# A change to a kernel

A Trainium2 kernel in raw Bass. Each change is traced through the code before it is run; then its result is given, and at the end why.

## The inputs

From the reference program:

~~~python
kernel_name = 'mk_macaron_d1_jaxref_r8_6c8691'
~~~

The reference program's inputs, by name, type and shape:

~~~text
L0_attn_x: float32 [2, 1024, 128]
L0_attn_Wq: float32 [128, 128]
L0_attn_Wk: float32 [128, 128]
L0_attn_Wv: float32 [128, 128]
L0_attn_Wo: float32 [128, 128]
L0_ffn_Wqkv: float32 [6, 128, 3072]
L0_ffn_q_scale: float32 [6, 64]
L0_ffn_k_scale: float32 [6, 64]
L0_ffn_Wo: float32 [6, 1024, 128]
L0_ffn_ln_g: float32 [6, 128]
L0_ffn_ln_b: float32 [6, 128]
L0_ffn_W1: float32 [6, 128, 682]
L0_ffn_b1: float32 [6, 682]
L0_ffn_W2: float32 [6, 341, 128]
L0_ffn_b2: float32 [6, 128]
~~~

## The kernel

This version passes the check below. Parts that the changes do not touch are left out, as marked.

~~~python
from contextlib import ExitStack
import numpy as np
import concourse.bass as bass
from concourse import mybir
FP32 = mybir.dt.float32
BF16 = mybir.dt.bfloat16
INT32 = mybir.dt.int32
ALU = mybir.AluOpType
ACT = mybir.ActivationFunctionType
AX_X = mybir.AxisListType.X
P = 128
BATCH, SEQ, DIM = 2, 1024, 128
DEPTH, HEADS, DHEAD = 6, 16, 64
WINDOW = 32
INNER = HEADS * DHEAD
FF = int(DIM * 4 * 2 / 3)
FFB = [P, P, FF - 2 * P]
TILES = BATCH * SEQ // P
PAIRS = TILES // 2
TPB = SEQ // P
PADDED = WINDOW + SEQ
KEYS = 64 + WINDOW
QUAD = 4 * KEYS
BODIES = DEPTH * PAIRS
MASKED = -1.0e30
RSQRT_MAGIC = float(0x5F3759DF)
# ... lines 27 to 33 stand in the diff
REST = [x for x in TURN if "*" in x]
SKIPPED = len(TURN) - len(FIRST_TURN)
def job(n, name):
    if isinstance(n, int) and n == 0:
        return FIRST_TURN.index(name)
    if isinstance(n, int) and n == BODIES:
        return len(TURN) * BODIES - SKIPPED + REST.index(name)
    return n * len(TURN) + (TURN.index(name) - SKIPPED)
def bank_of(n, name):
    if isinstance(n, int):
        return 5 + job(n, name) % 3
    return 5 + (TURN.index(name) - SKIPPED) % 3
assert len(TURN) % 3 == 0
def of_tile_before(s, name):
    return "B" + name if s else "A*" + name
def wait(eng, sem, value):
    if not (isinstance(value, int) and value <= 0):
        eng.wait_ge(sem, value)
def known(eng, value):
    return value if isinstance(value, int) else eng.snap(value)
def pair_column(n):
    p = n % PAIRS
    return p * (2 * P) + p // (PAIRS // 2) * WINDOW + WINDOW
# ... lines 57 to 63 left out
def spread(ap, shape):
    return ap.unsqueeze(2).broadcast_to(shape)
class Rsqrt:
# ... lines 67 to 70 left out
    def step(self):
        e, k = self.eng, self.k
        if k:
            e.wait_ge(self.done, self.count + k)
        if k == 0:
            i = e.tensor_scalar(self.xc, self.x, 1e-24, None, ALU.max)
        elif k == 1:
            i = e.tensor_scalar(self.y.bitcast(INT32), self.xc.bitcast(INT32), -0.5, RSQRT_MAGIC, ALU.mult, ALU.add)
        elif k % 3 == 2:
            i = e.scalar_tensor_tensor(self.a, self.y, -0.5, self.y, ALU.mult, ALU.mult)
        elif k % 3 == 0:
            i = e.tensor_tensor(self.b, self.a, self.xc, ALU.mult)
        else:
            i = e.scalar_tensor_tensor(self.y, self.b, 1.5, self.y, ALU.add, ALU.mult)
        i.then_inc(self.done, 1)
        self.k += 1
    def rest(self):
        while self.k < STEPS:
            self.step()
def layernorm_to_columns(nc, base, xT, ident, psum, name):
    with ExitStack() as ctx:
        sb = lambda n, s: ctx.enter_context(nc.sbuf_tensor(f"{name}_{n}", s, FP32))
        sem = lambda n: ctx.enter_context(nc.semaphore(f"{name}_{n}"))
# ... lines 94 to 96 left out
        stats, newton, normed, turned, evacuated = (sem(x) for x in ("stats", "newton", "normed", "turned", "evacuated"))
        block = ctx.enter_context(nc.Block())
        @block.vector
        def _(dve):
            full = [P, TILES, DIM]
            dve.tensor_reduce(mean[:], base[:], AX_X, ALU.add).then_inc(stats, 1)
            dve.wait_ge(stats, 1)
            dve.tensor_scalar(mean[:], mean[:], -1.0 / DIM, None, ALU.mult).then_inc(stats, 1)
            dve.wait_ge(stats, 2)
            dve.tensor_tensor(centred[:], base[:], spread(mean[:], full), ALU.add).then_inc(stats, 1)
            dve.wait_ge(stats, 3)
            dve.tensor_tensor(square[:], centred[:], centred[:], ALU.mult).then_inc(stats, 1)
            dve.wait_ge(stats, 4)
            dve.tensor_reduce(var[:], square[:], AX_X, ALU.add).then_inc(stats, 1)
            dve.wait_ge(stats, 5)
            dve.tensor_scalar(var[:], var[:], 1.0 / DIM, 1e-5, ALU.mult, ALU.add).then_inc(stats, 1)
            dve.wait_ge(stats, 6)
            Rsqrt(dve, newton, 0, var[:], varc[:], rstd[:], ta[:], tb[:]).rest()
            dve.wait_ge(newton, STEPS)
            dve.tensor_tensor(centred[:], centred[:], spread(rstd[:], full), ALU.mult).then_inc(normed, 1)
        @block.tensor
        def _(pe):
            pe.wait_ge(normed, 1)
            for t in range(TILES):
                last = nc.tensor.transpose(psum[:, t // 4, t % 4 * P:(t % 4 + 1) * P], centred[:, t, :], ident[:])
                if t % 4 == 3:
                    last.then_inc(turned, 1)
        @block.scalar
        def _(act):
            for g in range(TILES // 4):
                act.wait_ge(turned, g + 1)
                c = pair_column(2 * g)
                nc.scalar.activation(xT[:, c:c + 4 * P], psum[:, g, :], ACT.Copy).then_inc(evacuated, 1)
def add_half_of_columns(nc, base, xT, ident, psum, name):
    with ExitStack() as ctx:
        sem = lambda n: ctx.enter_context(nc.semaphore(f"{name}_{n}"))
        turned, added = sem("turned"), sem("added")
        block = ctx.enter_context(nc.Block())
        @block.tensor
        def _(pe):
            for t in range(TILES):
                c = pair_column(t // 2) + t % 2 * P
                last = nc.tensor.transpose(psum[:, t // 4, t % 4 * P:(t % 4 + 1) * P], xT[:, c:c + P], ident[:])
                if t % 4 == 3:
                    last.then_inc(turned, 1)
        @block.vector
        def _(dve):
            for g in range(TILES // 4):
                dve.wait_ge(turned, g + 1)
                tiles = base[:, 4 * g:4 * g + 4, :].rearrange("p t d -> p (t d)")
                dve.scalar_tensor_tensor(tiles, psum[:, g, :], 0.5, tiles, ALU.mult, ALU.add).then_inc(added, 1)
def stack(nc, dram, const, xT, psum, name):
# ... lines 149 to 151 left out
    with ctx:
        def sb(n, shape, dt=FP32):
            return ctx.enter_context(nc.sbuf_tensor(f"{name}_{n}", shape, dt))
        def sem(n):
            return ctx.enter_context(nc.semaphore(f"{name}_{n}"))
        w_qkv = sb("w_qkv", [P, 3 * INNER])
        w_o = sb("w_o", [P, INNER // P, DIM])
# ... lines 159 to 162 left out
        x1T = sb("x1T", [P, BATCH * PADDED])
        xs = sb("xs", [P, 2, P])
        turn_tables = sb("turn_tables", [P, 2, 4 * DHEAD])
# ... lines 166 to 168 left out
        rnorm = sb("rnorm", [P, 2 * HEADS])
        na, nb = sb("na", [P, 2 * HEADS]), sb("nb", [P, 2 * HEADS])
        straight = sb("straight", [P, 4, 512])
        crossed = sb("crossed", [P, 4, 512])
        qk = sb("qk", [P, 4, 512])
# ... lines 174 to 182 left out
        oT = sb("oT", [P, 8, 2 * P])
        y1 = sb("y1", [P, 2 * P])
        xs2 = sb("xs2", [P, 2 * P])
        x_tok = sb("x_tok", [P, 2, P])
        lmean, lvar, lvarc, rstd, la, lb = (sb(x, [P, 2]) for x in ("lmean", "lvar", "lvarc", "rstd", "la", "lb"))
        xc_tok = sb("xc_tok", [P, 2, P])
        lsq = sb("lsq", [P, 2, P])
        xn_tok = sb("xn_tok", [P, 2, P])
        xnT = sb("xnT", [P, 2 * P])
        up = sb("up", [P, 3, 2 * P])
# ... lines 193 to 206 stand in the diff
        def s_bank(q):
            return psum[:, 3 + q % 2, 0:QUAD]
        @block.sync
        def _(sp):
            def load_half(l, half):
                if not (isinstance(l, int) and l == 0):
                    sp.wait_ge(proj_full, known(sp, 6 * TILES * l - 3 + 3 * half))
                view = lambda ap: ap.rearrange("p (t h n) -> p t h n", t=3, h=2)[:, :, half, :]
                sp.dma_start(view(w_qkv[:]), view(dram["Wqkv"][bass.ds(l, 1), :, :].rearrange("o p n -> (o p) n"))).then_inc(loaded[half], 16)
            def load_scales(l):
                wait(sp, tables_done, known(sp, TILES * l))
                sp.dma_start(qk_scales[:], dram["qk_scales"][bass.ds(l, 1), :, :].rearrange("o p n -> p (o n)")).then_inc(scales_loaded, 16)
            def load_wo(l):
                if not (isinstance(l, int) and l == 0):
                    wait(sp, tr_full, known(sp, job(PAIRS * l, "A*WO") + 1))
                sp.dma_start(w_o[:], dram["Wo"][bass.ds(l, 1), :, :].rearrange("o (j p) n -> p (o j) n", p=P)).then_inc(wo_loaded, 16)
            def load_ffn(l):
                wait(sp, x2_done, known(sp, PAIRS * l))
                sp.dma_start(w_1[:], dram["W1"][bass.ds(l, 1), :, :].rearrange("o p n -> p (o n)")).then_inc(ffn_loaded, 16)
                sp.dma_start(w_2[:, 0:2, :], dram["W2"][bass.ds(l, 1), 0:2 * P, :].rearrange("o (j p) n -> p (o j) n", p=P)).then_inc(ffn_loaded, 16)
                sp.dma_start(w_2[0:FFB[2], 2, :], dram["W2"][bass.ds(l, 1), 2 * P:FF, :].rearrange("o p n -> p (o n)")).then_inc(ffn_loaded, 16)
                sp.dma_start(ffn_cols[:], dram["ffn_cols"][bass.ds(l, 1), :, :].rearrange("o p n -> p (o n)")).then_inc(ffn_loaded, 16)
            def move_v(n, s):
                wait(sp, v_evac, 2 * (2 * n + s) + 2)
                now, before = v_tok[:, s, :], v_tok[:, 1 - s, :]
                sp.dma_start(v_win[0:WINDOW, s, 0, :], before[P - WINDOW:P, :]).then_inc(v_moved, 16)
                sp.dma_start(v_win[WINDOW:KEYS, s, 0, :], now[0:64, :]).then_inc(v_moved, 16)
                sp.dma_start(v_win[:, s, 1, :], now[WINDOW:P, :]).then_inc(v_moved, 16)
            def layer(l, first, last):
# ... lines 236 to 242 left out
                with sp.Fori(1, PAIRS - 1) as p:
                    move_v(n + p, 0)
                    move_v(n + p, 1)
                move_v(n + PAIRS - 1, 0)
                if not last:
# ... lines 248 to 250 left out
                move_v(n + PAIRS - 1, 1)
# ... lines 252 to 258 left out
            with sp.Fori(1, DEPTH - 1) as l:
                layer(l, False, False)
            layer(DEPTH - 1, False, True)
        @block.tensor
        def _(pe):
            def project(i, par, c):
                if c == 0:
# ... lines 266 to 272 stand in the diff
                if what == "q":
                    pe.wait_ge(loaded[half], i // TILES * 16 + 16)
                nc.tensor.matmul(psum[:, c % 3, :], xs[:, par, :], w_qkv[:, at:at + 512],
                                 start=True, stop=True).then_inc(proj_full, 1)
            def scores(n, s, q):
                i, par = (2 * n + s, s) if q < 2 else (2 * n + s - 1, 1 - s)
                wait(pe, exp_done, 4 * i + q - 1)
                if q == 0:
                    pe.wait_ge(tr_evac, job(n, "AB"[s] + "KT0") + 1)
                    wait(pe, kprev_done, i)
                if q == 2:
                    pe.wait_ge(tr_evac, job(n, of_tile_before(s, "KT1")) + 1)
                mask = masks[:, bass.ds(n % (TPB // 2) * QUAD, QUAD)] if par == 0 else masks[:, QUAD:2 * QUAD]
                nc.tensor.matmul(s_bank(q), ident16[:], mask, start=True, stop=False, skip_group_check=True)
                for pr in range(2):
                    for b in range(2):
                        last = nc.tensor.matmul(
                            s_bank(q)[64 * b:64 * b + 64, pr * 2 * KEYS:(pr + 1) * 2 * KEYS],
                            qT[:, 2 * q + pr, 64 * b:64 * b + 64], kT[:, par, 2 * q + pr, :, 64 * b:64 * b + KEYS],
                            start=False, stop=True, skip_group_check=True)
                last.then_inc(s_full, 1)
            def tenant(n, name):
                wait(pe, tr_evac, job(n, name) - 2)
                return psum[:, bank_of(n, name), :]
            def turn_qk(n, s, what, half):
# ... lines 298 to 304 stand in the diff
            def turn_probs(n, s, q):
                bank = tenant(n, of_tile_before(s, f"PT{q}"))
                pe.wait_ge(probs_normed, 4 * (2 * n + s - 1) + q + 1)
                for h in range(4):
                    last = nc.tensor.transpose(bank[0:KEYS, h * P:(h + 1) * P], probs_n[:, q, h * KEYS:(h + 1) * KEYS], ident[:])
                last.then_inc(tr_full, 1)
            def times_v(n, s, half):
                bank = tenant(n, of_tile_before(s, f"OT{half}"))
                pe.wait_ge(tr_evac, job(n, of_tile_before(s, f"PT{2 * half + 1}")) + 1)
                if half == 0:
                    pe.wait_ge(v_moved, 48 * (2 * n + s))
                for pr in range(4):
                    for b in range(2):
                        for h2 in range(2):
                            h = 8 * half + 2 * pr + h2
                            last = nc.tensor.matmul(
                                bank[64 * h2:64 * h2 + 64, pr * P + 64 * b:pr * P + 64 * b + 64],
                                v_win[:, 1 - s, b, h * DHEAD:(h + 1) * DHEAD],
# ... lines 323 to 335 stand in the diff
                for t in range(2):
                    last = nc.tensor.transpose(bank[:, t * P:(t + 1) * P], xs2[:, t * P:(t + 1) * P], ident[:])
                last.then_inc(tr_full, 1)
            def ffn_columns(n):
                bank = tenant(n, "B*XN")
                pe.wait_ge(xn_done, n)
                for t in range(2):
                    last = nc.tensor.transpose(bank[:, t * P:(t + 1) * P], xn_tok[:, t, :], ident[:])
                last.then_inc(tr_full, 1)
            def ffn_up(n, j):
                bank = tenant(n, f"B*H{j}")
                if j == 0:
                    pe.wait_ge(tr_evac, job(n, "B*XN") + 1)
                    pe.wait_ge(ffn_loaded, (n - 1) // PAIRS * 64 + 64)
                m = FFB[j]
                nc.tensor.matmul(bank[0:m, 0:2 * P], w_1[:, j * P:j * P + m], xnT[:], start=True, stop=True, skip_group_check=True)
                nc.tensor.matmul(bank[0:m, 2 * P:4 * P], w_1[:, FF + j * P:FF + j * P + m], xnT[:],
                                 start=True, stop=True, skip_group_check=True).then_inc(tr_full, 1)
            def ffn_down(n):
                bank = tenant(n, "B*FO")
                pe.wait_ge(hidden_done, 3 * n)
                for j, m in enumerate(FFB):
                    last = nc.tensor.matmul(bank[:, 0:2 * P], w_2[0:m, j, :], hidden[0:m, j, :], start=(j == 0), stop=(j == 2))
                last.then_inc(tr_full, 1)
            def turn(n):
                first = isinstance(n, int) and n == 0
                for s in range(2):
                    i = 2 * n + s
                    before = not (first and s == 0)
                    ffn = not first and s == 1
                    project(i, s, 0)
                    project(i, s, 1)
                    if before:
# ... lines 369 to 371 left out
                    if ffn:
                        ffn_tokens(n)
                    if before:
                        turn_probs(n, s, 0)
                        turn_probs(n, s, 1)
                        scores(n, s, 2)
                        times_v(n, s, 0)
# ... lines 379 to 384 stand in the diff
                    if ffn:
                        ffn_columns(n)
                    if s == 0:
                        if before:
                            turn_probs(n, s, 2)
                            turn_probs(n, s, 3)
# ... lines 391 to 408 stand in the diff
            over_turns(pe, turn)
            turn_qk(BODIES, 0, "QT", 1)
            turn_qk(BODIES, 0, "KT", 1)
            turn_probs(BODIES, 0, 0)
            turn_probs(BODIES, 0, 1)
            scores(BODIES, 0, 2)
            times_v(BODIES, 0, 0)
            scores(BODIES, 0, 3)
# ... lines 417 to 423 stand in the diff
                ffn_up(BODIES, j)
            ffn_down(BODIES)
        @block.scalar
        def _(act):
            def evac(n, name):
                act.wait_ge(tr_full, job(n, name) + 1)
                return psum[:, bank_of(n, name), :]
            def evac_q(n, s, half):
                bank = evac(n, "AB"[s] + "QT0" if half == 0 else of_tile_before(s, "QT1"))
                wait(act, s_full, 4 * (2 * n + s - 1 - half) + 2 * half + 2)
                nc.scalar.activation(qT[:, 4 * half:4 * half + 4, :], bank.rearrange("p (j t) -> p j t", j=4),
                                     ACT.Copy, scale=8.0).then_inc(tr_evac, 1)
            def evac_k(n, s, half):
                bank, par = (evac(n, "AB"[s] + "KT0"), s) if half == 0 else (evac(n, of_tile_before(s, "KT1")), 1 - s)
                bank = bank.rearrange("p (j t) -> p j t", j=4)
                act.wait_ge(zeroed, 2)
                for h2 in range(2):
                    r = slice(64 * h2, 64 * h2 + 64)
                    last = nc.scalar.activation(kT[r, par, 4 * half:4 * half + 4, h2, WINDOW:], bank[r], ACT.Copy)
                last.then_inc(tr_evac, 1)
            def evac_v(i, par, half):
                act.wait_ge(proj_full, 6 * i + 3 * half + 3)
                wait(act, v_moved, 48 * i)
                nc.scalar.activation(v_tok[:, par, 512 * half:512 * half + 512], psum[:, 2, :], ACT.Copy).then_inc(v_evac, 1)
            def square(i, c):
                act.wait_ge(proj_full, 6 * i + c + c // 2 + 1)
                wait(act, norm2_done, 4 * (i - 1) + c + 1)
                nc.scalar.activation(squares[:, c, :], psum[:, c % 2, :], ACT.Square).then_inc(squared, 1)
            def exps(i, q):
                act.wait_ge(max_done, 4 * i + q + 1)
                wait(act, probs_normed, 4 * (i - 1) + q + 1)
                for h in range(4):
                    at, one = slice(h * KEYS, (h + 1) * KEYS), slice(4 * q + h, 4 * q + h + 1)
                    last = nc.scalar.activation(probs[:, q, at], s_bank(q)[:, at], ACT.Exp, bias=neg_top[:, one], accum_out=total[:, one])
                last.then_inc(exp_done, 1)
            def evac_p(n, s, q):
                bank = evac(n, of_tile_before(s, f"PT{q}"))
                nc.scalar.activation(pT[:, q, :], bank[0:KEYS, :], ACT.Copy).then_inc(tr_evac, 1)
            def evac_o(n, s, half):
                bank = evac(n, of_tile_before(s, f"OT{half}"))
                nc.scalar.activation(oT[:, 4 * half:4 * half + 4, (1 - s) * P:(2 - s) * P], bank.rearrange("p (j t) -> p j t", j=4),
                                     ACT.Copy).then_inc(tr_evac, 1)
            def evac_wo(n):
                bank = evac(n, "A*WO")
                wait(act, x1_done, n - 1)
                nc.scalar.activation(y1[:], bank[:, 0:2 * P], ACT.Copy).then_inc(tr_evac, 1)
            def evac_ffn_tokens(n):
                bank = evac(n, "B*XT")
                nc.scalar.activation(x_tok[:], bank[:, 0:2 * P].rearrange("p (t d) -> p t d", t=2), ACT.Copy).then_inc(tr_evac, 1)
            def evac_ffn_columns(n):
                bank = evac(n, "B*XN")
                act.wait_ge(ffn_loaded, (n - 1) // PAIRS * 64 + 64)
                nc.scalar.activation(xnT[:], bank[:, 0:2 * P], ACT.Identity, bias=ffn_cols[:, 1:2], scale=ffn_cols[:, 0:1]).then_inc(tr_evac, 1)
            def evac_up(n, j):
                m = FFB[j]
                bank = evac(n, f"B*H{j}")
                wait(act, hidden_done, 3 * (n - 1))
                nc.scalar.activation(gate[0:m, j, :], bank[0:m, 2 * P:4 * P], ACT.Gelu, bias=ffn_cols[0:m, 5 + j:6 + j])
                nc.scalar.activation(up[0:m, j, :], bank[0:m, 0:2 * P], ACT.Identity, bias=ffn_cols[0:m, 2 + j:3 + j]).then_inc(tr_evac, 1)
            def evac_down(n):
                bank = evac(n, "B*FO")
                wait(act, x2_done, n - 1)
                nc.scalar.activation(y2[:], bank[:, 0:2 * P], ACT.Identity, bias=ffn_cols[:, 8:9]).then_inc(tr_evac, 1)
            def turn(n):
                first = isinstance(n, int) and n == 0
                for s in range(2):
                    i = 2 * n + s
                    before = not (first and s == 0)
                    ffn = not first and s == 1
# ... lines 493 to 496 left out
                    if before:
# ... lines 498 to 500 left out
                    if ffn:
                        evac_ffn_tokens(n)
                    if before:
# ... lines 504 to 508 left out
                    if before:
# ... lines 510 to 514 left out
                    if s == 0:
                        if before:
                            evac_p(n, s, 2)
                            evac_p(n, s, 3)
                        exps(i, 0)
                        if before:
                            evac_o(n, s, 1)
                            evac_wo(n)
# ... lines 523 to 536 stand in the diff
            over_turns(act, turn)
            exps(2 * BODIES - 1, 1)
            evac_q(BODIES, 0, 1)
            evac_k(BODIES, 0, 1)
            evac_p(BODIES, 0, 0)
            evac_p(BODIES, 0, 1)
            exps(2 * BODIES - 1, 2)
# ... lines 544 to 551 left out
            for j in range(3):
                evac_up(BODIES, j)
            evac_down(BODIES)
        @block.vector
        def _(dve):
            def shift(n, s):
                c = pair_column(n) + s * P
                dve.tensor_scalar(xs[0:64, s, :], xT[0:64, bass.ds(c, P)], 1.0, None, ALU.mult)
                dve.tensor_scalar(xs[64:P, s, :], xT[64:P, bass.ds(c - 1, P)], 1.0, None, ALU.mult).then_inc(xs_done, 1)
            def top_of(i, q):
                dve.wait_ge(s_full, 4 * i + q + 1)
                dve.tensor_reduce(neg_top[:, 4 * q:4 * q + 4], heads4(s_bank(q)), AX_X, ALU.max, negate=True).then_inc(max_done, 1)
            def invert_sum(i, q):
                dve.wait_ge(exp_done, 4 * i + q + 1)
                wait(dve, probs_normed, 4 * (i - 1) + q + 1)
                dve.reciprocal(rtotal[:, 4 * q:4 * q + 4], total[:, 4 * q:4 * q + 4]).then_inc(rec_done, 1)
            def rotate(i, par, c, between=lambda count: None):
                bank = psum[:, c % 2, :].rearrange("p (h d) -> p h d", d=DHEAD)
                t = turn_tables[:, par, :].rearrange("p (f d) -> p f d", f=4)
                cos, sin = t[:, 2 * (c % 2), :], t[:, 2 * (c % 2) + 1, :]
# ... lines 572 to 578 stand in the diff
                dve.tensor_tensor(straight_c, bank, cos.unsqueeze(1).broadcast_to([P, 8, DHEAD]), ALU.mult)
                between(1)
                for lo, hi in ((0, hd), (hd, 0)):
                    x = dve.tensor_tensor(crossed_c[:, :, lo:lo + hd], bank[:, :, hi:hi + hd],
                                          sin[:, lo:lo + hd].unsqueeze(1).broadcast_to([P, 8, hd]), ALU.mult)
                x.then_inc(rotary_done, 1)
                between(1)
                wait(dve, newton, STEPS * (2 * (i - 1) + c // 2 + 1))
                dve.tensor_reduce(norm2[:, 8 * c:8 * c + 8], squares[:, c, :].rearrange("p (h d) -> p h d", d=DHEAD),
                                  AX_X, ALU.add).then_inc(norm2_done, 1)
            def norms(i, half):
# ... lines 590 to 604 stand in the diff
            def layernorm(n, step):
                full = [P, 2, P]
                if step == 0:
                    dve.wait_ge(tr_evac, job(n, "B*XT") + 1)
                    x = dve.tensor_reduce(lmean[:], x_tok[:], AX_X, ALU.add)
                else:
                    dve.wait_ge(ln_done, 6 * (n - 1) + step)
                if step == 1:
                    x = dve.tensor_scalar(lmean[:], lmean[:], -1.0 / DIM, None, ALU.mult)
                if step == 2:
                    x = dve.tensor_tensor(xc_tok[:], x_tok[:], spread(lmean[:], full), ALU.add)
                if step == 3:
                    x = dve.tensor_tensor(lsq[:], xc_tok[:], xc_tok[:], ALU.mult)
                if step == 4:
                    x = dve.tensor_reduce(lvar[:], lsq[:], AX_X, ALU.add)
                if step == 5:
                    x = dve.tensor_scalar(lvar[:], lvar[:], 1.0 / DIM, 1e-5, ALU.mult, ALU.add)
                x.then_inc(ln_done, 1)
            def layernorm_rsqrt(n):
                dve.wait_ge(ln_done, 6 * n)
                return Rsqrt(dve, ln_newton, STEPS * (n - 1), lvar[:], lvarc[:], rstd[:], la[:], lb[:])
            def layernorm_apply(n):
                dve.wait_ge(ln_newton, STEPS * n)
                dve.tensor_tensor(xn_tok[:], xc_tok[:], spread(rstd[:], [P, 2, P]), ALU.mult).then_inc(xn_done, 1)
            def gated(n, j):
                m = FFB[j]
                dve.wait_ge(tr_evac, job(n, f"B*H{j}") + 1)
                dve.tensor_tensor(hidden[0:m, j, :], up[0:m, j, :], gate[0:m, j, :], ALU.mult).then_inc(hidden_done, 1)
            def ffn_residual(n):
                c = pair_column(n - 1)
                dve.wait_ge(tr_evac, job(n, "B*FO") + 1)
                dve.tensor_tensor(xT[:, bass.ds(c, 2 * P)], y2[:], x1T[:, bass.ds(c, 2 * P)], ALU.add).then_inc(x2_done, 1)
            def turn(n):
                first = isinstance(n, int) and n == 0
                last = isinstance(n, int) and n == BODIES - 1
                for s in range(2):
                    i = 2 * n + s
                    before = not (first and s == 0)
                    ffn = not first and s == 1
                    if ffn:
                        attention_residual(n)
                    rotate(i, s, 0)
                    if not (last and s == 1):
                        shift(n + s, 1 - s)
                    if before:
                        invert_sum(i - 1, 1)
                    rotate(i, s, 1)
                    roots = norms(i, 0)
                    roots.step()
                    if before:
                        previous_keys(n, s)
                        roots.step()
                        top_of(i - 1, 2)
                    for step in range(6):
                        roots.step()
                        if ffn:
                            layernorm(n, step)
                    if before:
                        top_of(i - 1, 3)
                    root = layernorm_rsqrt(n) if ffn else None
                    def root_steps(count):
                        for _ in range(count if ffn else 0):
                            root.step()
# ... lines 668 to 677 stand in the diff
                    root_steps(STEPS - root.k if ffn else 0)
                    if ffn:
# ... lines 680 to 698 stand in the diff
            dve.memset(v_tok[:], 0.0).then_inc(zeroed, 1)
            dve.memset(norm2[:], 1.0).then_inc(zeroed, 1)
            dve.memset(x1T[:], 0.0).then_inc(zeroed, 1)
            dve.wait_ge(zeroed, 4)
            shift(0, 0)
            over_turns(dve, turn)
            end = 2 * BODIES - 1
            invert_sum(end, 1)
            top_of(end, 2)
# ... lines 708 to 713 stand in the diff
            layernorm_rsqrt(BODIES).rest()
            layernorm_apply(BODIES)
            for j in range(3):
                gated(BODIES, j)
            ffn_residual(BODIES)
        @block.gpsimd
        def _(pool):
            def fold(i, n, s):
                pool.wait_ge(scales_loaded, i // TILES * 16 + 16)
                wait(pool, norm2_done, 4 * (i - 1))
                at = (n % (TPB // 2) * 2 + s) * (4 * DHEAD)
                pool.tensor_tensor(turn_tables[:, s, :], tables[:, bass.ds(at, 4 * DHEAD)], qk_scales[:], ALU.mult).then_inc(tables_done, 1)
            def normalise(i, q):
                pool.wait_ge(rec_done, 4 * i + q + 1)
                pool.tensor_tensor(heads4(probs_n[:, q, :]), heads4(probs[:, q, :]),
                                   spread(rtotal[:, 4 * q:4 * q + 4], [P, 4, KEYS]), ALU.mult).then_inc(probs_normed, 1)
# ... lines 730 to 742 stand in the diff
                for s in range(2):
                    i = 2 * n + s
                    before = not (first and s == 0)
                    add(i, 0)
# ... lines 747 to 764 stand in the diff
            normalise(2 * BODIES - 1, 1)
            normalise(2 * BODIES - 1, 2)
            normalise(2 * BODIES - 1, 3)
def window_attention(nc, dram, const, base, xT, psum):
    ident, ident16, masks = const["ident"], const["ident16"], const["masks"]
    HD = DIM // HEADS
    BLOCKS = 2 * TILES
    ctx = ExitStack()
    with ctx:
        def sb(n, shape, dt=FP32):
            return ctx.enter_context(nc.sbuf_tensor(f"wa_{n}", shape, dt))
        def sem(n):
            return ctx.enter_context(nc.semaphore(f"wa_{n}"))
# ... lines 778 to 791 left out
        oT = sb("oT", [P, P])
        loaded, kv_full, kv_evac, q_spread = sem("loaded"), sem("kv_full"), sem("kv_evac"), sem("q_spread")
        s_full, max_done, exp_done = sem("s_full"), sem("max_done"), sem("exp_done")
        rec_done, probs_normed = sem("rec_done"), sem("probs_normed")
        p_turned, p_evac, o_full, o_evac = sem("p_turned"), sem("p_evac"), sem("o_full"), sem("o_evac")
        o_turned, oT_evac, y_full, y_added = sem("o_turned"), sem("oT_evac"), sem("y_full"), sem("y_added")
        k_zeroed = sem("k_zeroed")
# ... lines 799 to 803 left out
        def _(sp):
# ... lines 805 to 807 left out
        def _(pe):
            pe.wait_ge(loaded, 32)
            for g in range(GROUPS):
                if g >= 8:
                    pe.wait_ge(kv_evac, g - 7)
                if g < 8:
                    c = pair_column(2 * (g % 4))
                    nc.tensor.matmul(psum[:, g % 8, :], w[:, g // 4, :], xT[:, c:c + 4 * P], start=True, stop=True).then_inc(kv_full, 1)
                else:
                    for j in range(4):
                        b = 4 * (g - 8) + j
                        c = pair_column(b // 4) + b % 4 * 64 - WINDOW
                        last = nc.tensor.matmul(psum[0:KEYS, g % 8, j * P:(j + 1) * P], xT[:, c:c + KEYS], w[:, 2, :],
                                                start=True, stop=True, skip_group_check=True)
                    last.then_inc(kv_full, 1)
            pe.wait_ge(kv_evac, GROUPS)
            def scores(t, s, q):
                wait(pe, exp_done, 4 * t + q - 1)
                pe.wait_ge(q_spread, t + 1)
                mask = masks[:, bass.ds(t // 2 % (TPB // 2) * QUAD, QUAD)] if s == 0 else masks[:, QUAD:2 * QUAD]
                nc.tensor.matmul(s_bank(q), ident16[:], mask, start=True, stop=False, skip_group_check=True)
                for h in range(4):
                    for b in range(2):
                        last = nc.tensor.matmul(s_bank(q)[64 * b:64 * b + 64, h * KEYS:(h + 1) * KEYS],
                                                q_heads[:, s, 4 * q + h, 64 * b:64 * b + 64],
                                                k_tile[:, s, 64 * b:64 * b + KEYS], start=False, stop=True, skip_group_check=True)
                last.then_inc(s_full, 1)
            def turn_probs(t, q):
                wait(pe, p_evac, 4 * t + q - 1)
                pe.wait_ge(probs_normed, 4 * t + q + 1)
                for h in range(4):
                    last = nc.tensor.transpose(psum[0:KEYS, 2 + q % 2, h * P:(h + 1) * P], probs_n[:, q, h * KEYS:(h + 1) * KEYS], ident[:])
                last.then_inc(p_turned, 1)
            def tile(t, s):
# ... lines 842 to 848 left out
                wait(pe, o_evac, t)
                pe.wait_ge(p_evac, 4 * t + 4)
                for h in range(HEADS):
                    for b in range(2):
                        last = nc.tensor.matmul(psum[64 * b:64 * b + 64, 4, h * HD:(h + 1) * HD],
# ... lines 854 to 856 left out
                last.then_inc(o_full, 1)
                pe.wait_ge(o_evac, t + 1)
                wait(pe, oT_evac, t)
                nc.tensor.transpose(psum[:, 5, 0:P], o_tok[:], ident[:]).then_inc(o_turned, 1)
# ... lines 861 to 869 left out
        def _(act):
# ... lines 871 to 880 left out
            def exps(t, q):
                act.wait_ge(max_done, 4 * t + q + 1)
                wait(act, probs_normed, 4 * (t - 1) + q + 1)
                for h in range(4):
                    at, one = slice(h * KEYS, (h + 1) * KEYS), slice(4 * q + h, 4 * q + h + 1)
                    last = nc.scalar.activation(probs[:, q, at], s_bank(q)[:, at], ACT.Exp, bias=neg_top[:, one], accum_out=total[:, one])
# ... lines 887 to 907 left out
        def _(dve):
            dve.memset(kTall[:], 0.0).then_inc(k_zeroed, 1)
            def top_of(t, q):
                dve.wait_ge(s_full, 4 * t + q + 1)
                dve.tensor_reduce(neg_top[:, 4 * q:4 * q + 4], heads4(s_bank(q)), AX_X, ALU.max, negate=True).then_inc(max_done, 1)
# ... lines 913 to 932 left out
        def _(pool):
# ... lines 934 to 960 left out
def macaron(nc, dram, out):
    ctx = ExitStack()
    with ctx:
        def sb(n, shape, dt=FP32):
            return ctx.enter_context(nc.sbuf_tensor(n, shape, dt))
        base = sb("base", [P, TILES, DIM])
        xT = sb("xT", [P, BATCH * PADDED])
# ... lines 968 to 972 left out
        psum = ctx.enter_context(nc.psum_tensor("psum", [P, 8, 512], FP32))
        with ExitStack() as load:
# ... lines 975 to 978 left out
            def _(sp):
# ... lines 980 to 984 left out
            def _(dve):
# ... lines 986 to 995 left out
        with ExitStack() as store:
# ... lines 997 to 999 left out
            def _(sp):
                sp.dma_start(out.rearrange("t p d -> p t d"), base[:]).then_inc(stored, 16)
                sp.wait_ge(stored, 16)
def rotary_constants():
    f = np.float32
    half = np.arange(0, DHEAD, 2, dtype=f)
# ... lines 1006 to 1011 left out
    scale = (base_scale[None, :].astype(f) ** power[:, None].astype(f)).astype(f)
    scale = np.concatenate([scale, scale], -1)
# ... lines 1014 to 1058 left out
~~~

## The check

Each version is built for the chip and then run in the instruction-level simulator with its race detector on. The run must end, and the outputs must be finite and agree with the reference within bounds. A version can fail by a data race, a semaphore race, a deadlock, NaN or inf, wrong values, a read of memory that it has not written, or a refusal by the build. The simulator fills memory that was never written with NaN and refuses most reads of bytes that still belong to an earlier tile.

## Change 1, to the kernel above

~~~diff
--- before.py
+++ after.py
@@ -27,7 +27,7 @@
 STEPS = 11
 CHUNKS = ["q0", "k0", "v0", "q1", "k1", "v1"]
 TURN_A = ["*QT1", "*KT1", "*PT0", "*PT1", "*OT0", "QT0", "KT0", "*PT2", "*PT3", "*OT1", "*WO"]
-TURN_B = ["QT1", "KT1", "*XT", "PT0", "PT1", "OT0", "QT0", "KT0", "*XN", "*H0", "*H1", "PT2", "PT3", "*H2",
+TURN_B = ["QT1", "KT1", "*XT", "PT0", "PT1", "OT0", "QT0", "KT0", "*XN", "*H0", "*H1", "*H2", "PT2", "PT3",
           "OT1", "*FO"]
 TURN = ["A" + x for x in TURN_A] + ["B" + x for x in TURN_B]
 FIRST_TURN = [x for x in TURN if "*" not in x]
@@ -193,14 +193,15 @@
         gate = sb("gate", [P, 3, 2 * P])
         hidden = sb("hidden", [P, 3, 2 * P])
         y2 = sb("y2", [P, 2 * P])
-        proj_full, s_full, tr_full = sem("proj_full"), sem("s_full"), sem("tr_full")
+        proj_full, s_full, tr_full, wo_begun = sem("proj_full"), sem("s_full"), sem("tr_full"), sem("wo_begun")
         tr_evac, v_evac, squared, exp_done = sem("tr_evac"), sem("v_evac"), sem("squared"), sem("exp_done")
         zeroed = sem("zeroed")
         xs_done, max_done, rec_done = (sem(x) for x in ("xs_done", "max_done", "rec_done"))
-        rotary_done, norm2_done, newton = sem("rotary_done"), sem("norm2_done"), sem("newton")
+        rotary_done, norm2_done, newton, k_normed = sem("rotary_done"), sem("norm2_done"), sem("newton"), sem("k_normed")
+        x1_begun = sem("x1_begun")
         kprev_done, x1_done, xs2_done, ln_done, xn_done = (sem(x) for x in ("kprev_done", "x1_done", "xs2_done", "ln_done", "xn_done"))
         hidden_done, x2_done, ln_newton = sem("hidden_done"), sem("x2_done"), sem("ln_newton")
-        tables_done, probs_normed, qk_added, qk_normed = (sem(x) for x in ("tables_done", "probs_normed", "qk_added", "qk_normed"))
+        tables_done, probs_normed, qk_added, q_normed = (sem(x) for x in ("tables_done", "probs_normed", "qk_added", "q_normed"))
         loaded = [sem("first_heads_loaded"), sem("last_heads_loaded")]
         scales_loaded, wo_loaded, ffn_loaded, v_moved = (sem(x) for x in ("scales_loaded", "wo_loaded", "ffn_loaded", "v_moved"))
         block = ctx.enter_context(nc.Block())
@@ -266,7 +267,9 @@
                     pe.wait_ge(xs_done, i + 1)
                 what, half = CHUNKS[c][0], int(CHUNKS[c][1])
                 at = {"q": 0, "k": INNER, "v": 2 * INNER}[what] + 512 * half
-                if what == "v":
+                if c == 5 and par == 0 and not (isinstance(i, int) and i == 0):
+                    pe.wait_ge(x1_begun, i // 2)
+                elif what == "v":
                     wait(pe, v_evac, 2 * i + half)
                 else:
                     wait(pe, norm2_done, 4 * i + 2 * half + c % 3 - 1)
@@ -298,7 +301,7 @@
                 name, i = ("AB"[s] + what + "0", 2 * n + s) if half == 0 else (of_tile_before(s, what + "1"), 2 * n + s - 1)
                 bank = tenant(n, name)
                 c = 2 * half + "QK".index(what[0])
-                pe.wait_ge(qk_normed, 4 * i + c + 1)
+                pe.wait_ge(q_normed if what[0] == "Q" else k_normed, 2 * i + half + 1)
                 for j in range(4):
                     last = nc.tensor.transpose(bank[:, j * P:(j + 1) * P], qk[:, c, j * P:(j + 1) * P], ident[:])
                 last.then_inc(tr_full, 1)
@@ -323,13 +326,18 @@
                                 pT[:, h // 4, h % 4 * P + 64 * b:h % 4 * P + 64 * b + 64],
                                 start=True, stop=True, skip_group_check=True)
                 last.then_inc(tr_full, 1)
-            def times_wo(n):
-                bank = tenant(n, "A*WO")
-                pe.wait_ge(tr_evac, job(n, "A*OT1") + 1)
-                pe.wait_ge(wo_loaded, (n - 1) // PAIRS * 16 + 16)
-                for j in range(8):
-                    last = nc.tensor.matmul(bank[:, 0:2 * P], w_o[:, j, :], oT[:, j, :], start=(j == 0), stop=(j == 7))
-                last.then_inc(tr_full, 1)
+            def times_wo(n, half):
+                if half == 0:
+                    pe.wait_ge(v_evac, 4 * BODIES if isinstance(n, int) and n == BODIES else 4 * n + 1)
+                    pe.wait_ge(tr_evac, job(n, "A*OT0") + 1)
+                    pe.wait_ge(wo_loaded, (n - 1) // PAIRS * 16 + 16)
+                    bank = psum[:, 2, :]
+                else:
+                    bank = tenant(n, "A*WO")
+                    pe.wait_ge(tr_evac, job(n, "A*OT1") + 1)
+                for j in range(4 * half, 4 * half + 4):
+                    last = nc.tensor.matmul(bank[:, 0:2 * P], w_o[:, j, :], oT[:, j, :], start=(j % 4 == 0), stop=(j % 4 == 3))
+                last.then_inc(tr_full if half else wo_begun, 1)
             def ffn_tokens(n):
                 bank = tenant(n, "B*XT")
                 pe.wait_ge(xs2_done, n)
@@ -379,6 +387,8 @@
                         scores(n, s, 3)
                     project(i, s, 3)
                     project(i, s, 4)
+                    if s == 0 and before:
+                        times_wo(n, 0)
                     turn_qk(n, s, "QT", 0)
                     turn_qk(n, s, "KT", 0)
                     project(i, s, 5)
@@ -391,18 +401,17 @@
                         scores(n, s, 0)
                         if before:
                             times_v(n, s, 1)
-                            times_wo(n)
                         scores(n, s, 1)
+                        if before:
+                            times_wo(n, 1)
                     else:
                         scores(n, s, 0)
                         if ffn:
-                            ffn_up(n, 0)
-                            ffn_up(n, 1)
+                            for j in range(3):
+                                ffn_up(n, j)
+                        scores(n, s, 1)
                         turn_probs(n, s, 2)
                         turn_probs(n, s, 3)
-                        if ffn:
-                            ffn_up(n, 2)
-                        scores(n, s, 1)
                         times_v(n, s, 1)
                         if ffn:
                             ffn_down(n)
@@ -417,7 +426,8 @@
             turn_probs(BODIES, 0, 2)
             turn_probs(BODIES, 0, 3)
             times_v(BODIES, 0, 1)
-            times_wo(BODIES)
+            times_wo(BODIES, 0)
+            times_wo(BODIES, 1)
             ffn_tokens(BODIES)
             ffn_columns(BODIES)
             for j in range(3):
@@ -523,14 +533,11 @@
                     else:
                         if ffn:
                             evac_ffn_columns(n)
+                            for j in range(3):
+                                evac_up(n, j)
                         exps(i, 0)
-                        if ffn:
-                            evac_up(n, 0)
-                            evac_up(n, 1)
                         evac_p(n, s, 2)
                         evac_p(n, s, 3)
-                        if ffn:
-                            evac_up(n, 2)
                         evac_o(n, s, 1)
                         if ffn:
                             evac_down(n)
@@ -572,7 +579,7 @@
                 dve.wait_ge(squared, 4 * i + c + 1)
                 if c == 0:
                     dve.wait_ge(tables_done, i + 1)
-                wait(dve, qk_normed, 4 * (i - 1) + c + 1)
+                wait(dve, (q_normed, k_normed)[c % 2], 2 * (i - 1) + c // 2 + 1)
                 straight_c = straight[:, c, :].rearrange("p (h d) -> p h d", d=DHEAD)
                 crossed_c = crossed[:, c, :].rearrange("p (h d) -> p h d", d=DHEAD)
                 hd = DHEAD // 2
@@ -590,15 +597,27 @@
                 dve.wait_ge(norm2_done, 4 * i + 2 * half + 2)
                 at = slice(HEADS * half, HEADS * half + HEADS)
                 return Rsqrt(dve, newton, STEPS * (2 * i + half), norm2[:, at], norm2c[:, at], rnorm[:, at], na[:, at], nb[:, at])
+            def scale_k(i, half):
+                c = 2 * half + 1
+                dve.wait_ge(newton, STEPS * (2 * i + half + 1))
+                dve.wait_ge(qk_added, 4 * i + c + 1)
+                dve.tensor_tensor(qk[:, c, :].rearrange("p (h d) -> p h d", d=DHEAD),
+                                  straight[:, c, :].rearrange("p (h d) -> p h d", d=DHEAD),
+                                  spread(rnorm[:, 8 * c:8 * c + 8], [P, 8, DHEAD]), ALU.mult).then_inc(k_normed, 1)
             def previous_keys(n, s):
                 dve.wait_ge(tr_evac, job(n, of_tile_before(s, "KT1")) + 1)
                 keep = 1.0 if s == 1 else inside[:, bass.ds(n % (TPB // 2), 1)]
                 dve.tensor_scalar(kT[:, s, :, :, 0:WINDOW].rearrange("p j h t -> p (j h) t"),
                                   kT[:, 1 - s, :, :, P:P + WINDOW].rearrange("p j h t -> p (j h) t"), keep, None, ALU.mult).then_inc(kprev_done, 1)
+            def begin_residual(n):
+                c = pair_column(n - 1)
+                dve.wait_ge(wo_begun, n)
+                dve.tensor_tensor(x1T[:, bass.ds(c, 2 * P)], psum[:, 2, 0:2 * P], xT[:, bass.ds(c, 2 * P)], ALU.add).then_inc(x1_begun, 1)
             def attention_residual(n):
                 c = pair_column(n - 1)
+                dve.wait_ge(x1_begun, n)
                 dve.wait_ge(tr_evac, job(n, "A*WO") + 1)
-                dve.tensor_tensor(x1T[:, bass.ds(c, 2 * P)], y1[:], xT[:, bass.ds(c, 2 * P)], ALU.add).then_inc(x1_done, 1)
+                dve.tensor_tensor(x1T[:, bass.ds(c, 2 * P)], y1[:], x1T[:, bass.ds(c, 2 * P)], ALU.add).then_inc(x1_done, 1)
                 dve.wait_ge(x1_done, n)
                 dve.tensor_scalar(xs2[0:64, :], x1T[0:64, bass.ds(c, 2 * P)], 1.0, None, ALU.mult)
                 dve.tensor_scalar(xs2[64:P, :], x1T[64:P, bass.ds(c - 1, 2 * P)], 1.0, None, ALU.mult).then_inc(xs2_done, 1)
@@ -668,10 +687,14 @@
                     for _ in range(STEPS - roots.k):
                         root_steps(1)
                         roots.step()
+                    root_steps(1)
+                    scale_k(i, 0)
                     if before:
                         invert_sum(i - 1, 2)
                     root_steps(1)
                     rotate(i, s, 2, root_steps)
+                    if s == 0 and before:
+                        begin_residual(n)
                     root_steps(1)
                     if before:
                         invert_sum(i - 1, 3)
@@ -680,19 +703,17 @@
                         layernorm_apply(n)
                     rotate(i, s, 3)
                     roots = norms(i, 1)
-                    for _ in range(7):
+                    for _ in range(4):
                         roots.step()
                     top_of(i, 0)
+                    roots.rest()
+                    scale_k(i, 1)
                     if ffn:
-                        roots.step()
                         gated(n, 0)
-                        roots.step()
                         gated(n, 1)
-                    roots.rest()
-                    if ffn:
                         gated(n, 2)
+                    top_of(i, 1)
                     invert_sum(i, 0)
-                    top_of(i, 1)
                     if ffn:
                         ffn_residual(n)
             dve.memset(kT[:], 0.0).then_inc(zeroed, 1)
@@ -708,6 +729,7 @@
             top_of(end, 3)
             invert_sum(end, 2)
             invert_sum(end, 3)
+            begin_residual(BODIES)
             attention_residual(BODIES)
             for step in range(6):
                 layernorm(BODIES, step)
@@ -730,13 +752,13 @@
             def add(i, c):
                 pool.wait_ge(rotary_done, 4 * i + c + 1)
                 pool.tensor_tensor(straight[:, c, :], straight[:, c, :], crossed[:, c, :], ALU.add).then_inc(qk_added, 1)
-            def scale(i, c):
-                if c % 2 == 0:
-                    pool.wait_ge(newton, STEPS * (2 * i + c // 2 + 1))
-                    pool.wait_ge(qk_added, 4 * i + c + 2)
+            def scale_q(i, half):
+                c = 2 * half
+                pool.wait_ge(newton, STEPS * (2 * i + half + 1))
+                pool.wait_ge(qk_added, 4 * i + c + 1)
                 pool.tensor_tensor(qk[:, c, :].rearrange("p (h d) -> p h d", d=DHEAD),
                                    straight[:, c, :].rearrange("p (h d) -> p h d", d=DHEAD),
-                                   spread(rnorm[:, 8 * c:8 * c + 8], [P, 8, DHEAD]), ALU.mult).then_inc(qk_normed, 1)
+                                   spread(rnorm[:, 8 * c:8 * c + 8], [P, 8, DHEAD]), ALU.mult).then_inc(q_normed, 1)
             def turn(n):
                 first = isinstance(n, int) and n == 0
                 last = isinstance(n, int) and n == BODIES - 1
@@ -747,18 +769,16 @@
                     if before:
                         normalise(i - 1, 1)
                     add(i, 1)
-                    scale(i, 0)
-                    scale(i, 1)
+                    scale_q(i, 0)
                     if before:
                         normalise(i - 1, 2)
                     add(i, 2)
                     if before:
                         normalise(i - 1, 3)
                     add(i, 3)
+                    scale_q(i, 1)
                     if not (last and s == 1):
                         fold(i + 1, n + s, 1 - s)
-                    scale(i, 2)
-                    scale(i, 3)
                     normalise(i, 0)
             fold(0, 0, 0)
             over_turns(pool, turn)
~~~

### Trace

1. Hunks in order.
- `TURN_B`: `*H2` moves ahead of `PT2`, `PT3`; job numbers and banks 5..7.
- Semaphores: `wo_begun`, `k_normed`, `x1_begun` added; `qk_normed` becomes `q_normed`.
- `project`: c=5, par=0 waits `x1_begun`.
- `turn_qk`: waits on the split counters.
- `times_wo` splits; half 0 goes to PSUM bank 2.
- PE turn: half 0 after chunk 4, half 1 after `scores(n, s, 1)`; in tile B the ups and `scores` 1 move up. PE tail: both halves.
- ACT: three `evac_up` before `exps(i, 0)`.
- DVE: `rotate` wait, `scale_k`, `begin_residual`, `attention_residual`, turn order, tail.
- Pool: `scale_q` only, ahead of `fold`.

2. Does the job table match issue order? PE in tile B issues `ffn_columns`, `ffn_up` 0,1,2, `turn_probs` 2,3, `times_v` half 1, `ffn_down`: XN,H0,H1,H2,PT2,PT3,OT1,FO, as `TURN_B` now says. ACT evacuates XN, H0..H2, PT2, PT3, OT1, FO. `TURN` has 11+16=27 names, 27%3=0. `FIRST_TURN` drops starred names, leaving PT2, PT3, OT1 in order; `REST` keeps XT, XN, H0, H1, H2, FO, the tail's order. `tenant` waits for all jobs up to three earlier, so each bank is free. The tables agree.

3. `tr_full` counting: half 0 does `last.then_inc(tr_full if half else wo_begun, 1)`, so only half 1 is job `A*WO`. One increment per job remains. `load_wo` waits on `A*WO`; half 0 is earlier on PE, and matmuls complete in program order, so `w_o` is not replaced under it.

4. Bank 2. Chunks 2 and 5 use `c % 3` = 2. For n=1: tile i=2; `evac_v(2,0,0)` raises `v_evac` to 5 = 4n+1, the value half 0 waits for. It writes columns 0:256 with start at j=0, stop at j=3. DVE `begin_residual(1)` waits `wo_begun` 1, reads bank 2, and raises `x1_begun` to 1. Chunk 5 waits `x1_begun` i//2 = 1 before writing. The dropped `v_evac` 2i+1 = 5 was already waited by PE in `times_wo`. For n=0 the `isinstance(i, int) and i == 0` test falls to the old wait. For n=47 the waits are 189 and 47. Tail: `4 * BODIES` = 192 is all evacuations of 96 tiles. The next writer, chunk 2 of tile B, follows chunk 5 on PE. The Trainium skill's PSUM page makes any two engines on one bank and quadrant a collision; here ACT, PE, DVE, PE, ACT are strictly chained.

5. `oT` for half 0: j 0..3, both column halves. Columns 0:P came from `evac_o(n-1, 1, 0)`, columns P:2P from `evac_o(n, 0, 0)`, whose count `job(n, "A*OT0") + 1` is waited. Half 1 waits OT1. The next overwrite, `evac_o(n, 1, 0)`, waits for a later PE job. Closed by PE order.

6. Sum: `x1T` = half 0 + `xT`, then `attention_residual` adds `y1`, which holds j 4..7. Total is the old value. `xT` pair n-1 is rewritten only by `ffn_residual(n)`, at the end of tile B. The read-after-write on `x1T` has `dve.wait_ge(x1_begun, n)`. The c-1 column read belongs to the earlier pair, finished one turn before, or for the first pair of a batch to the padding that `dve.memset(x1T[:], 0.0)` wrote before the turns. `begin_residual` takes one PSUM and one SBUF input, which VectorE allows.

7. Could PE and DVE wait on each other in tile A? PE reaches half 0 after chunks 3 and 4, which need `norm2_done` 4i+1 and 4i+2, from `rotate` 0 and 1. DVE reaches `begin_residual` after `rotate(i, s, 2)`, needing square 2, hence chunk 3, issued before half 0. Half 0 also needs OT0 evacuated: PT1 needs `normalise(i-1, 1)`, from `invert_sum(i-1, 1)`, early in DVE's tile. `exps(i-1, 2)` and 3 need tops given before. ACT lines 493 to 514 are left out: if `evac_v(i, 0, 1)` stood ahead of `evac_o(n, 0, 0)`, a cycle would exist, since chunk 5 now follows half 0. `evac_q(n, 0, 0)` must follow `evac_o` in job order; the place of `evac_v` is not printed. No printed line shows a cycle.

8. `scale_k(i, 0)` on DVE waits `qk_added` 4i+2. Pool before `add(i, 1)`: `add(i, 0)`, `normalise(i-1, 1)`; both fed by earlier DVE work. `scale_k(i, 1)` waits 4i+4; Pool passes `normalise(i-1, 3)`, fed by `invert_sum(i-1, 3)` before `rotate` 3, and `scale_q(i, 0)`, whose newton steps are done. No cycle.

9. Overwriting `qk`: `scale_k(i, 0/1)` replaces columns PE transposed as KT0/KT1 of tile i-1. DVE's `previous_keys` waited for KT1's evacuation of that tile. `scale_q` follows through `newton`, whose last steps come after that wait; QT jobs precede KT1. `straight` and `crossed`: even c guarded by `q_normed` 2(i-1)+c//2+1, odd c by `k_normed`, which itself followed the `add`. `rnorm` is rewritten only after both rotates of its half. `scale_q` waits 4i+c+1: 4i+1 and 4i+3, exactly its own `add`, so Pool's cross-instruction read has a semaphore.

10. `turn_qk` waits 2i+half+1 in each counter; each increments twice per tile in half order. Counters have a single incrementing engine each.

11. Tile B progress. `top_of(i, 0)` needs `scores` 0, after `ffn_columns`, whose `xn_done` is raised before `rotate` 3. ACT then does XN and the ups, fed by PE directly after `scores` 0; `hidden_done` 3(n-1) is old. `gated` 0..2 follow, `top_of(i, 1)` needs `scores` 1 (`exp_done` 4i, old tile), then `invert_sum(i, 0)` needs `exps(i, 0)`, needing only top 0. `ffn_residual` needs FO: PT3 needs `normalise(i-1, 3)`, done. In tile A `scores` 1 follows `times_v`, with evacuations PT2, PT3 needing nothing later of DVE.

12. Newton stages: 3 loop steps, then 1, 1, 2 in `rotate`, 1: 8 of 11, the rest by `STEPS - root.k`. The second roots: 4, then `rest`. `fold(i+1)` now follows `scale_q(i, 1)`; nothing in tile i waits for it, and `rotate(i+1, ...)` waits `tables_done`. Table reuse is guarded by `norm2_done` 4i.

13. Weighing: no fault found. Riskiest new access is bank 2's loan to half 0, closed by `pe.wait_ge(x1_begun, i // 2)` and `v_evac` 4n+1. The remaining doubt is the unprinted ACT order in step 7. The forecast is a pass.

Verdict before the run: it passes the check (chance of passing: 85 in 100).

### Result

The version passed the check.

## Why change 1 passed

A near version failed with a data race:

~~~text
PsumBankConflict: PSUM bank conflict (core 0): PE WRITE(psum) and the earlier Activation READ(psum) both use PSUM bank 2, partitions 0-31, and nothing orders them: the earlier instruction is Activation instruction #7 and engine PE is only synchronized with Activation instructions through #6.
Prior Instruction I-1438 : ACT Activation wait:S[f1_proj_full]>=3 out=[dt.float32@f1_v_tok_set:[[2048, 128], [1, 512]]] in=[dt.float32@psum_set+1024:[[4096, 128], [1, 512]], 0, 1, 0] func=ActivationFunctionType.Copy  update:S[f1_v_evac]++1
[cut]
~~~

From that version to this one:

~~~diff
--- before.py
+++ after.py
@@ -268,6 +268,6 @@
                 what, half = CHUNKS[c][0], int(CHUNKS[c][1])
                 at = {"q": 0, "k": INNER, "v": 2 * INNER}[what] + 512 * half
-                if c == 5 and par == 0:
-                    wait(pe, x1_begun, i // 2)
+                if c == 5 and par == 0 and not (isinstance(i, int) and i == 0):
+                    pe.wait_ge(x1_begun, i // 2)
                 elif what == "v":
                     wait(pe, v_evac, 2 * i + half)
@@ -329,5 +329,5 @@
             def times_wo(n, half):
                 if half == 0:
-                    pe.wait_ge(v_evac, 4 * n + (n is not BODIES))
+                    pe.wait_ge(v_evac, 4 * BODIES if isinstance(n, int) and n == BODIES else 4 * n + 1)
                     pe.wait_ge(tr_evac, job(n, "A*OT0") + 1)
                     pe.wait_ge(wo_loaded, (n - 1) // PAIRS * 16 + 16)
@@ -616,4 +616,5 @@
             def attention_residual(n):
                 c = pair_column(n - 1)
+                dve.wait_ge(x1_begun, n)
                 dve.wait_ge(tr_evac, job(n, "A*WO") + 1)
                 dve.tensor_tensor(x1T[:, bass.ds(c, 2 * P)], y1[:], x1T[:, bass.ds(c, 2 * P)], ALU.add).then_inc(x1_done, 1)
~~~

The tightest place is PSUM bank 2. It now serves chunk 2, the first half of `times_wo`, and chunk 5.

For tile A of a later turn the chain holds. Half 0 waits for `v_evac` at `4 * n + 1`, `begin_residual` waits for `wo_begun` and raises `x1_begun`, and chunk 5 waits with `pe.wait_ge(x1_begun, i // 2)`. Turn 0 has no half 0, so `x1_begun` is still 0 there. The test `not (isinstance(i, int) and i == 0)` sends tile 0 to `wait(pe, v_evac, 2 * i + half)`, which is `v_evac` 1.

The near version lacked that test. `wait(pe, x1_begun, i // 2)` got the value 0 for i=0, and the helper `wait` emits nothing when an int is 0 or less. The earlier instruction in the message, I-1438, waits for `f1_proj_full` 3, reads bank 2 and increments `f1_v_evac`: that is `evac_v(0, 0, 0)`. The PE write is not named; it is likely chunk 5 of tile 0.

The deciding rule is in the message and also in the Trainium skill's PSUM page: two engines on one bank and quadrant must be ordered.

The trace in hindsight. The forecast was right. Step 4 decided it: it followed bank 2 from `evac_v` through half 0 and `begin_residual` to chunk 5, and it saw that tile 0 falls back to the `v_evac` wait, the very point where the near version raced. Recounted: 5 for n=1, 189 and 47 for n=47, 192 for the tail, 27 jobs, and 8 of 11 Newton steps.



Step 7 rested on left-out lines, the place of `evac_v(i, 0, 1)` on ACT relative to `evac_o(n, 0, 0)`. The pass settles that doubt: the cycle does not occur in the simulator. Behaviour on a chip is not run.

To carry over. When a wait for a bank's previous user is replaced by a wait for a new user in between, check the first trip, where the new user does not run: a helper that skips values of 0 then leaves the older reader unordered with the write.
